# A change to a kernel

A Trainium2 kernel in raw Bass. Each change is traced through the code before it is run; then its result is given, and at the end why.

## The inputs

From the reference program:

~~~python
kernel_name = 'mk_conv_preact_d2_conv_nhwc768_r2_3e757d'
~~~

The reference program's inputs, by name, type and shape:

~~~text
x: float32 [4, 32, 32, 384]
L0_conv_in_proj_w: float32 [384, 384]
L0_conv_conv_w: float32 [192, 1, 3, 3]
L0_conv_conv_b: float32 [192]
L0_conv_x_proj_w: float32 [4, 56, 192]
L0_conv_dt_projs_w: float32 [4, 192, 24]
L0_conv_dt_projs_b: float32 [4, 192]
L0_conv_A_logs: float32 [768, 16]
L0_conv_Ds: float32 [768]
L0_conv_out_norm_g: float32 [192]
L0_conv_out_norm_b: float32 [192]
L0_conv_out_proj_w: float32 [384, 192]
L1_conv_router_w: float32 [4, 384]
L1_conv_router_b: float32 [4]
L1_conv_fc1_w: float32 [4, 96, 384]
L1_conv_fc1_b: float32 [4, 96]
L1_conv_fc2_w: float32 [4, 384, 96]
L1_conv_fc2_b: float32 [4, 384]
~~~

## The kernel

This version passes the check below. Parts that the changes do not touch are left out, as marked.

~~~python
from contextlib import ExitStack
import concourse.bass as bass
from concourse import mybir
F32 = mybir.dt.float32
BF16 = mybir.dt.bfloat16
ALU = mybir.AluOpType
ACT = mybir.ActivationFunctionType
AX_X = mybir.AxisListType.X
P = 128
BATCH = 4
HW = 32
L = HW * HW
C = 384
NC = C // P
GN_GROUPS = 32
DI = 192
HALF = DI - P
N = 16
R = 24
DIRS = 4
KIND = 3
PAIRS = BATCH // 2
TT = L // P
PAD = HW + 2
EXPERTS = 4
HID = 96
BANK = 512
PIECES = 3
PR = 32
KEPT = ("wout", "gam", "bet", "wr", "rb", "w1", "b1", "w2", "b2", "spread", "eyeb")
UNIT = N
GROUP = 2 * UNIT
PROJ = 4
GROUPS = PAIRS * 2 * KIND
RING = 4
CROW_RING = 8
# ... lines 37 to 43 stand in the diff
def need(eng, semaphore, value):
    if isinstance(value, int) and value <= 0:
        return
    eng.wait_ge(semaphore, value)
def neighbours(chunk):
    assert C // GN_GROUPS <= P
    return [c for c in range(NC) if abs(c - chunk) <= 1]
def halves():
    return [slice(q * BANK, (q + 1) * BANK) for q in range(L // BANK)]
def load_unit(sp, d, unit, shared, s, rows):
    bc_row, kind, dts_row, par_row, u_row = rows
    for dst, src, arrived in (
        (unit["dtr"][:, s], d["dts_flat"][bass.ds(dts_row, 1)], "dt_loads"),
        (unit["wdt"][:, s], d["wdt"][bass.ds(par_row, 1)], "dt_loads"),
# ... lines 58 to 64 stand in the diff
def rows_of(g, s):
    po, kind = g // KIND, g % KIND
    k = po % 2 + 2 * s
    return (po * 2 + s) * 2, kind, po * 2 + s, k * KIND + kind, g
def unit_buffers(keep):
    area = keep["area"]
    return dict(
        u=area[:, 0:2],
        dtr=area[0:2 * PR, 2:4],
        bc=area[0:PIECES * PR, 4:6].bitcast(BF16).rearrange("p s (m l) -> p s m l", m=2),
        pick=area[0:PIECES * PR, 6:8].bitcast(BF16),
        wdt=keep["wdt"], par=keep["par"],
    )
def head(nc, d, keep, keep_from, shared):
    with ExitStack() as ctx:
        def sb(name, shape, dt=F32):
            return ctx.enter_context(nc.sbuf_tensor("h_" + name, shape, dt))
        def sem(name):
            return ctx.enter_context(nc.semaphore("h_" + name))
# ... lines 84 to 89 left out
        xt = sb("xt", [P, 2, NC, L])
        xn = sb("xn", [P, 2, NC, L])
        xpad = sb("xpad", [P, KIND, PAD, PAD])
        acc = sb("acc", [P, KIND, L])
        xc = sb("xc", [P, KIND, L])
        xct = sb("xct", [P, KIND, L])
        zt = sb("zt", [P, TT, 2 * DI])
        hi = sb("hi", [2 * PR, 2, L], BF16)
        mid = sb("mid", [2 * PR, 2, L], BF16)
        lo = sb("lo", [2 * PR, 2, L], BF16)
        rest = sb("rest", [2 * PR, 2, L])
        dts = sb("dts", [P, 2, L])
# ... lines 102 to 109 left out
        big = [ctx.enter_context(nc.psum_tensor(f"h_big{i}", [P, L], F32)) for i in range(2)]
        pz = [ctx.enter_context(nc.psum_tensor(f"h_pz{i}", [P, BANK], F32)) for i in range(2)]
        pst = ctx.enter_context(nc.psum_tensor("h_pst", [P, BANK], F32))
# ... lines 113 to 125 left out
        xpad_ready = sem("xpad_ready")
        z_done = sem("z_done")
        z_ready = sem("z_ready")
        z_out = sem("z_out")
        convolved = [sem(f"convolved{kind}") for kind in range(KIND)]
        xc_ready = sem("xc_ready")
        xct_ready = sem("xct_ready")
        u_out = sem("u_out")
        xd_done = sem("xd_done")
        hi_ready = sem("hi_ready")
        rest_ready = sem("rest_ready")
        mid_ready = sem("mid_ready")
# ... lines 138 to 143 stand in the diff
        def use_t(b, c):
            return b * NC + c if b < 3 else b * NC + c + KIND
        def use_x(pair, kind):
            return 3 * NC + kind if pair == 0 else BATCH * NC + KIND + kind
        def use_p(pair, k):
            return BATCH * NC + PAIRS * KIND + xd(pair, k)
        emptied = {}
        for b in range(BATCH):
            for c in range(NC):
                emptied[use_t(b, c)] = (xt_ready, b * NC + c + 1)
        for pair in range(PAIRS):
            for kind in range(KIND):
                emptied[use_x(pair, kind)] = (xpad_ready, pair * KIND + kind + 1)
            for k in range(PROJ):
                emptied[use_p(pair, k)] = (mid_ready, xd(pair, k) + 1)
        @block.sync
        def _(sp):
# ... lines 161 to 171 left out
                if b == 0:
                    weights(gavg=gavg)
                if b == 1:
                    weights(win=win, conv_p=conv_p, wx=wx)
            for b in range(BATCH):
                sp.wait_ge(xt_ready, NC * (b + 1))
                sp.dma_start(d["xt"][b].rearrange("c p l -> p c l"), xt[:, b % 2]).then_inc(xt_out[b], 16)
                if b == 1:
                    for name, src in keep_from.items():
                        sp.dma_start(keep[name][:], src).then_inc(shared["kept_in"], 16)
            for pair in range(PAIRS):
                if pair:
# ... lines 184 to 190 stand in the diff
                    for kind in range(KIND):
                        sp.wait_ge(ready, pair * KIND + kind + 1)
                        sp.dma_start(d["u"][pair, o, kind], t[:, kind]).then_inc(u_out, 16)
                for k in range(PROJ):
                    i, o, m = xd(pair, k), k // 2, k % 2
                    sp.wait_ge(lo_ready, i + 1)
                    for piece, t in enumerate((hi, mid, lo)):
# ... lines 198 to 209 stand in the diff
            def big_for(use):
                if use >= 2:
                    pe.wait_ge(*emptied[use - 2])
                return big[use % 2]
            def transposes(b):
                pe.wait_ge(x_in[b], 16)
                for c in range(NC):
                    buf = big_for(use_t(b, c))
                    for t in range(TT):
                        mm = pe.transpose(buf[:, t * P:(t + 1) * P], xin[b % 2][:, t, c * P:(c + 1) * P], eye[:])
                    mm.then_inc(turned, 1)
            def averages(b, step):
                if b == 0:
                    pe.wait_ge(weights_in["gavg"], 16)
                if step == 0:
# ... lines 225 to 227 left out
                    else:
                        need(pe, std_ready, b)
                else:
                    pe.wait_ge(var_stats, b + 1 if b < 2 else BATCH)
                for co in range(NC):
                    near = neighbours(co)
                    for ci in near:
                        rhs = mv[:, b, ci, 0:1] if step == 0 else chan_var[:, b, ci:ci + 1]
                        col = (b * 2 + step) * NC + co
                        mm = pe.matmul(pst[:, col:col + 1], gavg[:, ci * NC + co], rhs,
                                       start=(ci == near[0]), stop=(ci == near[-1]))
                mm.then_inc((mean_sums, var_sums)[step], 1)
            def in_proj_x(pair):
                pe.wait_ge(xn_ready, 2 * (pair + 1))
                pe.wait_ge(weights_in["win"], 16)
                for kind in range(KIND):
                    buf = big_for(use_x(pair, kind))
                    for q in halves():
                        if kind < 2:
                            for c in range(NC):
                                mm = pe.matmul(buf[:, q], win[:, c, 0:P], xn[:, kind, c, q], start=(c == 0), stop=(c == NC - 1))
                        else:
                            for b in range(2):
                                for c in range(NC):
                                    mm = pe.matmul(buf[b * HALF:(b + 1) * HALF, q], win[:, c, P:DI], xn[:, b, c, q],
                                                   start=(c == 0), stop=(c == NC - 1))
                    mm.then_inc(xh_done, 1)
            def in_proj_z(pair, tiles):
                for t in tiles:
                    i = pair * TT + t
                    need(pe, z_ready, i - 1)
                    for b in range(2):
                        for c in range(NC):
                            mm = pe.matmul(pz[i % 2][:, b * DI:(b + 1) * DI], xn[:, b, c, t * P:(t + 1) * P], win[:, c, DI:C],
                                           start=(c == 0), stop=(c == NC - 1))
                    mm.then_inc(z_done, 1)
            def x_proj(pair, tiles):
                for k in tiles:
                    o, b = k // 2, k % 2
                    src = xct if o else xc
# ... lines 268 to 270 left out
                    rest_rows = slice(b * HALF, (b + 1) * HALF)
                    for q in halves():
                        pe.matmul(buf[:, q], wx[:, 2 * o], src[:, b, q], start=True, stop=False)
                        mm = pe.matmul(buf[:, q], wx[rest_rows, 2 * o + 1], src[rest_rows, 2, q], start=False, stop=True)
                    mm.then_inc(xd_done, 1)
# ... lines 276 to 294 left out
            x_proj(0, range(2, PROJ))
            in_proj_z(1, range(4, TT))
            x_proj(1, range(PROJ))
        @block.scalar
        def _(act):
            def copy_xt(b):
                for c in range(NC):
# ... lines 302 to 305 left out
                    nc.scalar.copy(xt[:, b % 2, c], big[use_t(b, c) % 2][:]).then_inc(xt_ready, 1)
            def root(b):
                act.wait_ge(var_sums, b + 1 if b < 2 else BATCH)
                nc.scalar.activation(std[:, b], pst[:, (b * 2 + 1) * NC:(b * 2 + 2) * NC], ACT.Sqrt,
                                     bias=eps[:]).then_inc(std_ready, 1)
            def fill_xpad(pair, kinds):
                act.wait_ge(borders, 1)
                for kind in kinds:
                    act.wait_ge(xh_done, pair * KIND + kind + 1)
                    need(act, convolved[kind], pair * 9)
                    nc.scalar.copy(xpad[:, kind, 1:HW + 1, 1:HW + 1],
                                   big[use_x(pair, kind) % 2][:].rearrange("p (h w) -> p h w", h=HW)).then_inc(xpad_ready, 1)
            def silu_z(pair, tiles):
                for t in tiles:
                    i = pair * TT + t
                    act.wait_ge(z_done, i + 1)
                    need(act, z_out, 16 * pair)
                    nc.scalar.activation(zt[:, t], pz[i % 2][:, 0:2 * DI], ACT.Silu).then_inc(z_ready, 1)
            def silu_conv(pair, kind):
                act.wait_ge(weights_in["conv_p"], 16)
                act.wait_ge(convolved[kind], (pair + 1) * 9)
                need(act, u_out, U_STORED * pair)
                need(act, xct_ready, KIND * pair)
                need(act, xd_done, PROJ * pair)
                nc.scalar.activation(xc[:, kind], acc[:, kind], ACT.Silu, bias=conv_p[:, kind, 9:10]).then_inc(xc_ready, 1)
            def split(pair, k):
# ... lines 332 to 340 stand in the diff
            copy_xt(1)
            root(0)
            root(1)
            copy_xt(2)
            fill_xpad(0, range(KIND))
            copy_xt(3)
            silu_z(0, range(0, 4))
            silu_conv(0, 0)
            silu_z(0, range(4, 6))
            root(2)
            root(3)
# ... lines 352 to 366 left out
            for k in range(PROJ):
# ... lines 368 to 371 left out
        def convolve(eng, pair, kind, taps=range(9)):
            eng.wait_ge(weights_in["conv_p"], 16)
            eng.wait_ge(xpad_ready, pair * KIND + kind + 1)
            need(eng, xc_ready, (KIND * (pair - 1) + kind + 1) if pair else 0)
# ... lines 376 to 385 left out
        def _(dve):
            chain = ctx.enter_context(nc.semaphore("h_chain"))
# ... lines 388 to 393 left out
            def channel_stats(b):
                for c in range(NC):
                    dve.wait_ge(xt_ready, b * NC + c + 1)
                    for h, q in enumerate(halves()):
                        last = nc.vector.bn_stats(st[:, c, h], xt[:, b % 2, c, q])
                    link(last)
                    last = nc.vector.bn_aggr(mv[:, b, c], st[:, c].rearrange("p a s -> p (a s)"))
                last.then_inc(chan_stats, 1)
# ... lines 402 to 408 left out
            def normalise(b):
                dve.wait_ge(std_ready, b + 1)
                link(nc.vector.reciprocal(rstd[:, b], std[:, b]))
                need(dve, z_done, TT * (b // 2))
                for c in range(NC):
                    last = nc.vector.tensor_scalar(xn[:, b % 2, c], xt[:, b % 2, c], gmean[:, b, c:c + 1],
                                                   rstd[:, b, c:c + 1], ALU.subtract, ALU.mult)
                last.then_inc(xn_ready, 1)
            def split(pair, k):
                i = xd(pair, k)
                dve.wait_ge(hi_ready, i + 1)
                need(dve, lo_ready, max(i - 1, PROJ * pair))
# ... lines 421 to 447 left out
            for k in range(PROJ):
                split(1, k)
        @block.gpsimd
        def _(pool):
            nc.gpsimd.memset(xpad[:], 0.0).then_inc(borders, 1)
            for pair in range(PAIRS):
                for kind in range(KIND):
                    pool.wait_ge(xc_ready, pair * KIND + kind + 1)
                    need(pool, u_out, U_STORED * pair)
                    need(pool, xd_done, PROJ * pair)
                    nc.gpsimd.tensor_copy(xct[:, kind].rearrange("p (w h) -> p h w", w=HW),
                                          xc[:, kind].rearrange("p (h w) -> p h w", h=HW)).then_inc(xct_ready, 1)
                if pair == 0:
                    for k in range(PROJ):
                        lowest(pool, nc.gpsimd.tensor_tensor, k)
def scan(nc, d, keep, ys, shared):
    with ExitStack() as ctx:
        def sb(name, shape, dt=F32):
            return ctx.enter_context(nc.sbuf_tensor("s_" + name, shape, dt))
        def sem(name):
            return ctx.enter_context(nc.semaphore("s_" + name))
        eye = keep["eye"]
        unit_in = unit_buffers(keep)
        bc, pick = unit_in["bc"], unit_in["pick"]
        dtr, wdt, u = unit_in["dtr"], unit_in["wdt"], unit_in["u"]
        par = unit_in["par"]
        amin = sb("amin", [P, 2, N])
        aexp = sb("aexp", [P, 2, N])
        aneg = sb("aneg", [P, 2, N])
        dt_ = sb("dt", [P, 2, L])
        dtu = sb("dtu", [P, 2, L])
        ez, rz, qz = (ys["y1"][:, i] for i in range(3))
        lz = sb("lz", [P, L])
        a = sb("a", [P, RING, L])
        h = sb("h", [P, RING, L])
        hc = sb("hc", [P, HC_RING, L])
        du = sb("du", [P, L])
        crow = sb("crow", [P, CROW_RING, L])
# ... lines 486 to 497 stand in the diff
        hc_ready = sem("hc_ready")
        y_added = sem("y_added")
        y_taken = sem("y_taken")
        z_done = sem("z_done")
        z_taken = sem("z_taken")
        e_ready = sem("e_ready")
        l_ready = sem("l_ready")
        q_ready = sem("q_ready")
        s_ready = sem("s_ready")
        s2_ready = sem("s2_ready")
        s3_ready = sem("s3_ready")
        dt_ready = sem("dt_ready")
        dtu_ready = sem("dtu_ready")
        amin_ready = sem("amin_ready")
        aexp_ready = sem("aexp_ready")
        a_neg_ready = sem("a_neg_ready")
        dsum_ready = sem("dsum_ready")
        skip_ready = sem("skip_ready")
        block = ctx.enter_context(nc.Block())
        def groups(eng, body):
            body(0, False)
            with eng.Fori(1, GROUPS - 1) as g:
                body(g, False)
# ... lines 521 to 537 stand in the diff
            eng.wait_ge(s_ready, unit + 1)
            tt(qz, qz, ez, ALU.add).then_inc(s2_ready, 1)
        def times_u(eng, tt, g, unit, s):
            eng.wait_ge(loads[s], (g + 1) * LOADED)
            eng.wait_ge(dt_ready, unit + 1)
            tt(dtu[:, s], dt_[:, s], u[:, s], ALU.mult).then_inc(dtu_ready, 1)
        @block.sync
# ... lines 545 to 624 stand in the diff
        @block.scalar
        def _(act):
            def take_z(g, s, unit):
# ... lines 628 to 634 stand in the diff
            def exp_z(unit, s):
                act.wait_ge(e_ready, 2 * unit + 1)
                nc.scalar.activation(ez, ez, ACT.Exp, scale=-1.0).then_inc(e_ready, 1)
                act.wait_ge(amin_ready, unit + 1)
                nc.scalar.activation(aexp[:, s], amin[:, s], ACT.Exp).then_inc(aexp_ready, 1)
            def ln_z(unit):
                act.wait_ge(e_ready, 2 * unit + 2)
                nc.scalar.activation(lz[:], ez, ACT.Ln, bias=1.0).then_inc(l_ready, 1)
            def decay(g, j):
                step = g * GROUP + j
                s, n = j // UNIT % 2, j % UNIT
                if n == 0:
                    act.wait_ge(dt_ready, g * 2 + j // UNIT + 1)
# ... lines 648 to 668 stand in the diff
                        take_z(g + s, 1 - s, g * 2 + s + 1)
                    if n == PREP + 1:
                        abs_z(g * 2 + s + 1)
                    if n == PREP + 2:
                        exp_z(g * 2 + s + 1, 1 - s)
                    if n == PREP + 3:
                        ln_z(g * 2 + s + 1)
            act.preload_act_table_set("natural_log_exp_and_others")
            take_z(0, 0, 0)
# ... lines 678 to 685 stand in the diff
        @block.vector
        def _(dve):
            def clamp_a(g, s, unit):
                dve.wait_ge(dt_loads[s], (g + 1) * DT_LOADED)
                nc.vector.tensor_scalar(amin[:, s], par[:, s, 0:N], LOG_MAX, None, ALU.min).then_inc(amin_ready, 1)
            def softplus_1(unit):
                dve.wait_ge(e_ready, 2 * unit + 2)
                nc.vector.tensor_scalar(qz, ez, 1.0, -1.0, ALU.add, ALU.add).then_inc(q_ready, 1)
            def softplus_2(unit, s):
                dve.wait_ge(q_ready, unit + 1)
                dve.wait_ge(l_ready, unit + 1)
                nc.vector.tensor_tensor(qz, lz[:], qz, ALU.subtract).then_inc(s_ready, 1)
                dve.wait_ge(aexp_ready, unit + 1)
                nc.vector.tensor_scalar(aneg[:, s], aexp[:, s], -1.0, None, ALU.mult).then_inc(a_neg_ready, 1)
            def softplus_3(unit):
                dve.wait_ge(s2_ready, unit + 1)
                nc.vector.scalar_tensor_tensor(lz[:], ez, LN2, qz, ALU.mult, ALU.max).then_inc(s3_ready, 1)
            def softplus_4(unit, s):
                dve.wait_ge(s3_ready, unit + 1)
                nc.vector.scalar_tensor_tensor(dt_[:, s], rz, 0.0, lz[:], ALU.max, ALU.add).then_inc(dt_ready, 1)
            def take_y(g):
                dve.wait_ge(y_added, g * GROUP + GROUP)
                dve.wait_ge(skip_ready, g + 1)
                need(dve, y_stored, g * 16)
                nc.vector.tensor_tensor(yout[:], du[:], py[:], ALU.add).then_inc(y_taken, 1)
            def skip_part(g):
                dve.wait_ge(loads[1], (g + 1) * LOADED)
                nc.vector.tensor_tensor(dsum[:], par[:, 1, N + 1:N + 2], par[:, 1, N + 2:N + 3], ALU.add).then_inc(dsum_ready, 1)
                dve.wait_ge(dsum_ready, g + 1)
                need(dve, y_taken, g)
                nc.vector.tensor_scalar(du[:], u[:, 1], dsum[:], None, ALU.mult).then_inc(skip_ready, 1)
            def body(g, last):
                for j in range(GROUP):
                    s, n = j // UNIT, j % UNIT
                    step = g * GROUP + j
                    if n == 0:
                        dve.wait_ge(dtu_ready, g * 2 + s + 1)
                    if j == LAG - 1 and not (isinstance(g, int) and g == 0):
                        take_y(g - 1)
                    if j == GROUP - 1:
# ... lines 726 to 730 left out
                    need(dve, hc_ready, step - RING + 1)
                    f = flow(s)
                    nc.vector.tensor_tensor_scan(h[:, j % RING, f], a[:, j % RING, f], pb[:, j % 2, f], 0.0, ALU.mult, ALU.add)\
                      .then_inc(h_ready, 1)
                    if last and s == 1:
                        continue
                    unit = g * 2 + s + 1
                    if n == PREP:
                        clamp_a(g + s, 1 - s, unit)
                    if n == PREP + 3:
                        softplus_1(unit)
                    if n == PREP + 5:
                        softplus_2(unit, 1 - s)
                    if n == PREP + 7:
                        softplus_3(unit)
                    if n == PREP + 9:
                        softplus_4(unit, 1 - s)
            clamp_a(0, 0, 0)
            softplus_1(0)
            softplus_2(0, 0)
            add_e(dve, nc.vector.tensor_tensor, 0)
            softplus_3(0)
            softplus_4(0, 0)
            times_u(dve, nc.vector.tensor_tensor, 0, 0, 0)
            groups(dve, body)
            add_orientations(dve, nc.vector.tensor_tensor, ys, shared, 0)
            take_y(GROUPS - 1)
        @block.gpsimd
        def _(pool):
            def body(g, last):
                for j in range(GROUP):
# ... lines 762 to 768 stand in the diff
                        continue
                    if n == PREP + 5:
                        add_e(pool, nc.gpsimd.tensor_tensor, g * 2 + s + 1)
                    if n == PREP + 9:
                        times_u(pool, nc.gpsimd.tensor_tensor, g + s, g * 2 + s + 1, 1 - s)
            groups(pool, body)
def add_orientations(eng, tt, ys, shared, pair):
    for kind in range(KIND):
        eng.wait_ge(shared["y0_in"], 16 * (pair + 1))
        eng.wait_ge(shared["y1_in"], 16 * (pair + 1))
        whole = ys["y0"][:, kind].rearrange("p (h w) -> p h w", h=HW)
        tt(whole, whole, ys["y1"][:, kind].rearrange("p (w h) -> p h w", w=HW), ALU.add).then_inc(shared["sum_ready"], 1)
def tail(nc, d, keep, ys, shared):
    with ExitStack() as ctx:
        def sb(name, shape, dt=F32):
            return ctx.enter_context(nc.sbuf_tensor("t_" + name, shape, dt))
        def sem(name):
            return ctx.enter_context(nc.semaphore("t_" + name))
# ... lines 787 to 792 left out
        yg = sb("yg", [P, KIND, L])
# ... lines 794 to 806 left out
        x1 = sb("x1", [P, 2, NC, L])
        xn = sb("xn", [P, 2, NC, L])
# ... lines 809 to 816 left out
        combt = sb("combt", [PIECES * PR, L], BF16)
# ... lines 818 to 822 left out
        big = [ctx.enter_context(nc.psum_tensor(f"t_big{i}", [P, L], F32)) for i in range(2)]
        small = [ctx.enter_context(nc.psum_tensor(f"t_small{i}", [P, BANK], F32)) for i in range(3)]
        stat = ctx.enter_context(nc.psum_tensor("t_stat", [P, BANK], F32))
        y0_in, y1_in, sum_ready = shared["y0_in"], shared["y1_in"], shared["sum_ready"]
# ... lines 827 to 854 left out
        block = ctx.enter_context(nc.Block())
        def stage(b):
            nxt = b + 1 < BATCH
            steps = [("F1", b, 1)]
            steps += [("STA", b + 1)] if nxt else []
            steps += [("CT", b)]
            steps += [("STB", b + 1)] if nxt else []
            steps += [("F1", b, 2), ("SP", b, 0), ("SP", b, 1), ("SP", b, 2)]
            steps += [("LG", b + 1), ("F1", b + 1, 0)] if nxt else []
            steps += [("F2", b, t) for t in range(TT)]
            steps += [("BK", 1, k) for k in range(KIND)] if b == 0 else []
            steps += [("OP", b + 2, c) for c in range(NC)] if b + 2 < BATCH else []
            return steps
# ... lines 868 to 885 left out
        def _(sp):
            sp.dma_start(sz[:].rearrange("p t b c -> p t (b c)"), d["sz"][0]).then_inc(sz_in, 16)
            sp.dma_start(xt[0], d["xt"][0].rearrange("c p l -> p c l")).then_inc(xt_in[0], 16)
            sp.wait_ge(shared["y_stored"], 16 * GROUPS)
            sp.wait_ge(yt_done, TT)
            at = 2 * KIND
            sp.dma_start(y0[:], d["y_flat"][at:at + KIND].rearrange("t p l -> p t l")).then_inc(y0_in, 16)
            sp.dma_start(y1[:], d["y_flat"][at + KIND:at + 2 * KIND].rearrange("t p l -> p t l")).then_inc(y1_in, 16)
# ... lines 894 to 907 left out
        def _(pe):
            def y_to_tokens(pair, t):
                if t == 0:
                    pe.wait_ge(sum_ready, KIND * (pair + 1))
                for kind in range(KIND):
                    mm = pe.transpose(small_of("YT", pair, t)[:, kind * P:(kind + 1) * P], y0[:, kind, t * P:(t + 1) * P], eye[:])
                mm.then_inc(yt_done, 1)
            def gated_back(pair, kind):
                for t in range(TT):
                    if kind == 0:
                        pe.wait_ge(gate_ready, pair * TT + t + 1)
                    mm = pe.transpose(big_of("BK", pair, kind)[:, t * P:(t + 1) * P], gated[:, t, kind], eye[:])
                mm.then_inc(back_done, 1)
            def out_proj(b, c):
                pair, o = b // 2, b % 2
                r = slice(o * HALF, (o + 1) * HALF)
                pe.wait_ge(yg_ready, KIND * (pair + 1))
                for q in halves():
                    buf = big_of("OP", b, c)[:, q]
                    pe.matmul(buf, wout[:, 0, c * P:(c + 1) * P], yg[:, o, q], start=True, stop=False)
                    mm = pe.matmul(buf, wout[r, 1, c * P:(c + 1) * P], yg[r, 2, q], start=False, stop=True)
                mm.then_inc(op_done, 1)
            def average(b, step):
                pe.wait_ge(stats, 2 * b + step + 1)
                need(pe, lg_ready, b)
                for co in range(NC):
                    near = neighbours(co)
                    for ci in near:
                        rhs = mv[:, ci, 0:1] if step == 0 else chan_var[:, ci:ci + 1]
                        col = step * NC + co
                        mm = pe.matmul(stat[:, col:col + 1], gavg[:, ci * NC + co], rhs,
                                       start=(ci == near[0]), stop=(ci == near[-1]))
                mm.then_inc(sums, 1)
            def logits(b):
                pe.wait_ge(xn_ready, b + 1)
                for t in range(TT):
                    for c in range(NC):
                        mm = pe.matmul(stat[:, 64 + t * EXPERTS:64 + (t + 1) * EXPERTS], xn[:, b % 2, c, t * P:(t + 1) * P], wr[:, c],
                                       start=(c == 0), stop=(c == NC - 1))
                mm.then_inc(lg_done, 1)
            def first_layer(b, j):
                for q in halves():
                    for c in range(NC):
                        mm = pe.matmul(big_of("F1", b, j)[:, q], w1[:, c, j * P:(j + 1) * P], xn[:, b % 2, c, q],
                                       start=(c == 0), stop=(c == NC - 1))
                mm.then_inc(f1_done, 1)
            def turn_weights(b):
                pe.wait_ge(comb_ready, b + 1)
                buf = small_of("CT", b)[:].bitcast(BF16)
                for t in range(TT):
                    mm = pe.transpose(buf[0:PIECES * PR, t * P:(t + 1) * P], parts[:, t].rearrange("p a r -> p (a r)"), eyeb[:])
                mm.then_inc(ct_done, 1)
            def spread_weights(b, j):
                pe.wait_ge(small_taken, little.index(("CT", b)) + 1)
                for q in halves():
                    mm = pe.matmul(big_of("SP", b, j)[:, q], spread[:, j * P:(j + 1) * P], combt[0:PR, q], start=True, stop=True)
                mm.then_inc(sp_done, 1)
            def second_layer(b, t):
# ... lines 966 to 973 left out
                for c in range(NC):
                    mm = pe.matmul(ps[:, c * P:(c + 1) * P], x1[:, b % 2, c, tok], eye[:], start=False, stop=(c == NC - 1),
                                   skip_group_check=True)
                mm.then_inc(f2_done, 1)
# ... lines 978 to 987 left out
        def _(act):
            def take_yt(pair):
                for t in range(TT):
                    act.wait_ge(yt_done, pair * TT + t + 1)
                    need(act, gate_ready, TT * pair)
                    src = small_of("YT", pair, t)
                    nc.scalar.copy(yt[:, t, :, 0:P], src[:, 0:2 * P].rearrange("p (b c) -> p b c", b=2))
                    nc.scalar.copy(yt[:, t, :, P:DI], src[:, 2 * P:3 * P].rearrange("p (b c) -> p b c", b=2)).then_inc(small_taken, 1)
            def root_ln(pair):
                act.wait_ge(ln_stat, pair + 1)
                nc.scalar.activation(ln_r[:], ln_mv[:, :, :, 1], ACT.Sqrt, bias=eps[:]).then_inc(ln_std, 1)
            def take_back(pair):
                need(act, op_done, 2 * NC * pair)
                for kind in range(KIND):
                    act.wait_ge(back_done, pair * KIND + kind + 1)
                    nc.scalar.copy(yg[:, kind], big_of("BK", pair, kind)[:]).then_inc(yg_ready, 1)
            def root(b):
                act.wait_ge(sums, 2 * b + 2)
                nc.scalar.activation(std[:], stat[:, NC:2 * NC], ACT.Sqrt, bias=eps[:]).then_inc(std_ready, 1)
# ... lines 1007 to 1009 left out
            def gelu(b, j):
                act.wait_ge(f1_done, NC * b + j + 1)
                if j == 0:
                    need(act, f2_done, TT * b)
                    act.wait_ge(x1_ready, 2 * NC)
                nc.scalar.activation(hid[:, j], big_of("F1", b, j)[:], ACT.Gelu, bias=b1[:, j:j + 1]).then_inc(gelu_ready, 1)
            def take_weights(b):
                act.wait_ge(ct_done, b + 1)
                nc.scalar.copy(combt[:], small_of("CT", b)[0:PIECES * PR].bitcast(BF16)).then_inc(small_taken, 1)
            def take_out(b, tiles):
                for t in tiles:
                    i = b * TT + t
                    act.wait_ge(f2_done, i + 1)
                    need(act, out_stored[i % 4], 16 * (i // 4))
                    nc.scalar.copy(out[:, i % 4], small_of("F2", b, t)[:, 0:C]).then_inc(small_taken, 1)
# ... lines 1025 to 1050 left out
        def _(pool):
            def gate(pair):
                pool.wait_ge(sz_in, 16 * (pair + 1))
                need(pool, back_done, KIND * pair)
# ... lines 1055 to 1060 left out
            add_orientations(pool, nc.gpsimd.tensor_tensor, ys, shared, 1)
            gate(1)
        @block.vector
        def _(dve):
            chain = ctx.enter_context(nc.semaphore("t_chain"))
# ... lines 1066 to 1070 left out
            V = nc.vector
            def ln_stats(pair):
                for t in range(TT):
                    dve.wait_ge(small_taken, little.index(("YT", pair, t)) + 1)
                    for b in range(2):
                        last = V.bn_stats(ln_st[:, t, b], yt[:, t, b])
                link(last)
                for t in range(TT):
                    for b in range(2):
                        last = V.bn_aggr(ln_mv[:, t, b], ln_st[:, t, b])
                last.then_inc(ln_stat, 1)
            def ln_apply(pair):
                dve.wait_ge(ln_stat, pair + 1)
                for part in range(2):
                    tiles = range(part * TT // 2, (part + 1) * TT // 2)
                    for t in tiles:
                        for b in range(2):
                            last = V.scalar_tensor_tensor(yt[:, t, b], yt[:, t, b], ln_mv[:, t, b, 0:1], gam[:], ALU.subtract, ALU.mult)
                    link(last)
# ... lines 1090 to 1092 left out
                    for t in tiles:
                        for b in range(2):
                            last = V.scalar_tensor_tensor(yt[:, t, b], yt[:, t, b], ln_r[:, t, b:b + 1], bet[:], ALU.mult, ALU.add)
                        last.then_inc(yln, 1)
            def residual(b, c):
                dve.wait_ge(xt_in[b], 16)
                need(dve, f2_done, TT * (b - 1))
# ... lines 1100 to 1102 left out
                for h, q in enumerate(halves()):
                    last = V.bn_stats(st[:, c, h], x1[:, b % 2, c, q])
                link(last)
                last = V.bn_aggr(mv[:, c], st[:, c].rearrange("p a s -> p (a s)"))
                if c == NC - 1:
                    last.then_inc(stats, 1)
# ... lines 1109 to 1115 left out
            def normalise(b):
                dve.wait_ge(std_ready, b + 1)
                link(V.reciprocal(rstd[:], std[:]))
                need(dve, f1_done, NC * (b - 1))
                for c in range(NC):
                    last = V.tensor_scalar(xn[:, b % 2, c], x1[:, b % 2, c], gmean[:, c:c + 1], rstd[:, c:c + 1], ALU.subtract, ALU.mult)
                last.then_inc(xn_ready, 1)
            def route(b):
# ... lines 1124 to 1147 left out
                need(dve, ct_done, b)
# ... lines 1149 to 1197 left out
def kept(nc, ctx, d):
    def sb(name, shape, dt=F32):
        return ctx.enter_context(nc.sbuf_tensor("k_" + name, shape, dt))
# ... lines 1201 to 1205 left out
        spread=sb("spread", [PR, C], BF16),
    )
    keep["area"] = sb("area", [P, 2 * 4, L])
    keep["wdt"] = sb("wdt", [2 * PR, 2, P])
    keep["par"] = sb("par", [P, 2, N + 3])
    from_dram = dict(wout=d["wout"], gam=d["ln_g"].partition_broadcast(P), bet=d["ln_b"].partition_broadcast(P), wr=d["wr"],
                     rb=d["rb"].partition_broadcast(P), w1=d["w1"], b1=d["b1"], w2=d["w2"], b2=d["b2"], spread=d["spread"],
                     eyeb=d["eyeb"])
    return keep, from_dram
def bass_vision_mamba_moe(nc, x, eye, win, wx, gavg, conv_p, pick, wdt, par, wout, ln_g, ln_b, wr, rb, w1, b1, w2, b2, spread, eyeb, out):
    def scratch(name, shape, dt=F32):
        return nc.dram_tensor("scratch_" + name, shape, dt, kind="Internal").ap()
# ... lines 1218 to 1223 stand in the diff
        out=out.rearrange("b h w c -> b (h w) c"),
# ... lines 1225 to 1230 stand in the diff
        keep, keep_from = kept(nc, ctx, d)
        def sem(name):
            return ctx.enter_context(nc.semaphore(name))
        shared = dict(
            kept_in=sem("kept_in"),
            dt_loads=[sem(f"dt_loads{i}") for i in range(2)],
            loads=[sem(f"loads{i}") for i in range(2)],
            y_stored=sem("y_stored"), y0_in=sem("y0_in"), y1_in=sem("y1_in"),
            sum_ready=sem("sum_ready"),
        )
        head(nc, d, keep, keep_from, shared)
        def sb(name, shape):
            return ctx.enter_context(nc.sbuf_tensor("y_" + name, shape, F32))
        ys = dict(y0=sb("y0", [P, KIND, L]), y1=sb("y1", [P, KIND, L]), yout=sb("yout", [P, L]))
        scan(nc, d, keep, ys, shared)
        tail(nc, d, keep, ys, shared)
def lay_out(np, a):
# ... lines 1248 to 1258 left out
    for r in range(2):
# ... lines 1260 to 1262 left out
        for rows in (slice(0, HALF), slice(HALF, P)):
            wx[:, 1, rows, r * PR:(r + 1) * PR] = w[:, P:, R:]
            wx[:, 1, rows, (2 + r) * PR:(2 + r) * PR + R] = w[:, P:, 0:R]
# ... lines 1266 to 1271 left out
    pick = np.zeros((KIND, PIECES, 2, N, N, P), f)
    for kind in range(KIND):
        for b in range(2):
            cols = slice(0, P) if kind == b else slice(b * HALF, (b + 1) * HALF) if kind == 2 else slice(0, 0)
            for n in range(N):
                pick[kind, :, b, n, n, cols] = 1
    o["pick"] = pick.reshape(KIND, PIECES * PR, N * P).astype(np.dtype("bfloat16"))
    wdt = np.zeros((DIRS, KIND, 2 * PR, P), f)
    dw = a["L0_conv_dt_projs_w"].transpose(0, 2, 1)
    wdt[:, 0, 0:R] = dw[:, :, 0:P]
    wdt[:, 1, PR:PR + R] = dw[:, :, 0:P]
    wdt[:, 2, 0:R, 0:HALF] = dw[:, :, P:]
    wdt[:, 2, PR:PR + R, HALF:] = dw[:, :, P:]
    o["wdt"] = wdt.reshape(DIRS * KIND, 2 * PR, P)
    par = np.zeros((DIRS, KIND, P, N + 3), f)
    logs = a["L0_conv_A_logs"].reshape(DIRS, DI, N)
    skips = a["L0_conv_Ds"].reshape(DIRS, DI)
    for k in range(DIRS):
        par[k, :, :, 0:N] = by_kind(logs[k].T)
        par[k, :, :, N] = by_kind(a["L0_conv_dt_projs_b"][k])
        par[k, :, :, N + 1] = by_kind(skips[k % 2])
        par[k, :, :, N + 2] = by_kind(skips[k % 2 + 2])
    o["par"] = par.reshape(DIRS * KIND, P, N + 3)
# ... lines 1295 to 1311 left out
_INS = ["x", "eye", "win", "wx", "gavg", "conv_p", "pick", "wdt", "par", "wout", "ln_g", "ln_b", "wr", "rb", "w1", "b1", "w2",
# ... lines 1313 to 1331 left out
~~~

## The check

Each version is built for the chip and then run in the instruction-level simulator with its race detector on. The run must end, and the outputs must be finite and agree with the reference within bounds. A version can fail by a data race, a semaphore race, a deadlock, NaN or inf, wrong values, a read of memory that it has not written, or a refusal by the build. The simulator fills memory that was never written with NaN and refuses most reads of bytes that still belong to an earlier tile.

## Change 1, to the kernel above

~~~diff
--- before.py
+++ after.py
@@ -37,7 +37,6 @@
 HC_RING = 8
 LAG = 5
 AHEAD = 2
-C_AHEAD = 3
 PREP = 3
 LN2 = 0.693147
 LOG_MAX = 80.0
@@ -58,7 +57,6 @@
         (unit["par"][:, s], d["par"][bass.ds(par_row, 1)], "dt_loads"),
         (unit["u"][:, s], d["u_flat"][bass.ds(u_row, 1)], "loads"),
         (unit["bc"][:, s, 0], d["bc_flat"][bass.ds(bc_row, 1)], "loads"),
-        (unit["bc"][:, s, 1], d["bc_flat"][bass.ds(bc_row + 1, 1)], "loads"),
         (unit["pick"][:, s], d["pick"][bass.ds(kind, 1)], "loads"),
     ):
         sp.dma_start(dst, src.rearrange("a p l -> p (a l)")).then_inc(shared[arrived][s], 16)
@@ -138,6 +136,7 @@
         lo_ready = sem("lo_ready")
         bc_out = [sem(f"bc_out{i}") for i in range(2)]
         U_STORED = 16 * 2 * KIND
+        STORES = 16 * (4 + 2)
         block = ctx.enter_context(nc.Block())
         def xd(pair, k):
             return pair * PROJ + k
@@ -184,7 +183,7 @@
                     sp.wait_ge(turned, NC * BATCH)
                     sp.wait_ge(u_out, U_STORED)
                     for i in range(2):
-                        sp.wait_ge(bc_out[i], 16 * 4 * PROJ // 2)
+                        sp.wait_ge(bc_out[i], STORES * PROJ // 2)
                     load_unit(sp, d, unit_buffers(keep), shared, 0, rows_of(0, 0))
                 store_z(pair)
                 for o, (t, ready) in enumerate(((xc, xc_ready), (xct, xct_ready))):
@@ -198,12 +197,14 @@
                         at = piece * PR + m * N
                         sp.dma_start(d["bc"][pair, o, :, at:at + N], t[:, i % 2]).then_inc(bc_out[i % 2], 16)
                     sp.dma_start(d["dts"][pair, o, :, m * PR:(m + 1) * PR], dts[2 * PR:P, i % 2]).then_inc(bc_out[i % 2], 16)
+                    for r in range(2):
+                        sp.dma_start(d["c"][pair, o, r, m], dts[r * PR + N:(r + 1) * PR, i % 2]).then_inc(bc_out[i % 2], 16)
             for b in range(BATCH):
                 sp.wait_ge(xt_out[b], 16)
             sp.wait_ge(z_out, 16 * PAIRS)
             sp.wait_ge(u_out, U_STORED * PAIRS)
             for i in range(2):
-                sp.wait_ge(bc_out[i], 16 * 4 * PAIRS * PROJ // 2)
+                sp.wait_ge(bc_out[i], STORES * PAIRS * PROJ // 2)
         @block.tensor
         def _(pe):
             pe.wait_ge(weights_in["eye"], 16)
@@ -332,9 +333,9 @@
                 i = xd(pair, k)
                 src = big[use_p(pair, k) % 2]
                 act.wait_ge(xd_done, i + 1)
-                need(act, bc_out[i % 2], 16 * 4 * (i // 2))
+                need(act, bc_out[i % 2], STORES * (i // 2))
                 nc.scalar.copy(hi[:, i % 2], src[0:2 * PR, :]).then_inc(hi_ready, 1)
-                nc.scalar.copy(dts[2 * PR:P, i % 2], src[2 * PR:P, :])
+                nc.scalar.copy(dts[:, i % 2], src[:])
                 act.wait_ge(rest_ready, i + 1)
                 nc.scalar.copy(mid[:, i % 2], rest[:, i % 2]).then_inc(mid_ready, 1)
             copy_xt(0)
@@ -486,12 +487,11 @@
         dsum = sb("dsum", [P, 1])
         yout = ys["yout"]
         pb = ctx.enter_context(nc.psum_tensor("s_pb", [P, 2, L], F32))
-        pc = ctx.enter_context(nc.psum_tensor("s_pc", [P, L], F32))
+        pz = ctx.enter_context(nc.psum_tensor("s_pz", [P, L], F32))
         py = ctx.enter_context(nc.psum_tensor("s_py", [P, L], F32))
         dt_loads, loads, y_stored = shared["dt_loads"], shared["loads"], shared["y_stored"]
         b_row = sem("b_row")
-        c_row = sem("c_row")
-        crow_ready = sem("crow_ready")
+        crow_in = [sem(f"crow_in{i}") for i in range(CROW_RING)]
         a_ready = sem("a_ready")
         b_ready = sem("b_ready")
         h_ready = sem("h_ready")
@@ -521,17 +521,6 @@
             body(GROUPS - 1, True)
         def prepares(n, s, last):
             return n == PREP and not (last and s == 1)
-        def c_steps(j, last):
-            s, n = j // UNIT, j % UNIT
-            steps = [j + C_AHEAD]
-            if not (last and s == 1):
-                if n == PREP:
-                    steps = []
-                elif n in (PREP + 1, PREP + 2):
-                    steps = [j + C_AHEAD - 1]
-                elif n == PREP + 3:
-                    steps = [j + C_AHEAD - 1, j + C_AHEAD]
-            return [i for i in steps if not (last and i >= GROUP)]
         def flow(s):
             return slice(None, None, -1) if s else slice(None)
         def add_e(eng, tt, unit):
@@ -545,80 +534,79 @@
         def _(sp):
             load_unit(sp, d, unit_in, shared, 1, rows_of(0, 1))
             sp.wait_ge(shared["kept_in"], 16 * len(KEPT))
-            with sp.Fori(1, GROUPS) as g:
-                rows = [[sp.snap(v) for v in rows_of(g, s)] for s in range(2)]
-                last_y = sp.snap(g - 1)
-                steps = [sp.snap(g * GROUP - GROUP + (s + 1) * UNIT) for s in range(2)]
-                for s in range(2):
-                    sp.wait_ge(h_ready, steps[s])
-                    sp.wait_ge(c_row, steps[s])
-                    if s == 1:
-                        sp.wait_ge(skip_ready, g)
-                    load_unit(sp, d, unit_in, shared, s, rows[s])
-                sp.wait_ge(y_taken, g)
-                sp.dma_start(d["y_flat"][bass.ds(last_y, 1)].rearrange("a p l -> p (a l)"), yout[:]).then_inc(y_stored, 16)
+            def load_crow(g, j):
+                s, n = j // UNIT, j % UNIT
+                step = g * GROUP + j
+                need(sp, hc_ready, step - CROW_RING + 1)
+                kind = g % KIND
+                for half, m in enumerate((kind * (2 - kind), (kind + 1) // 2)):
+                    row = (((g // KIND) * 2 + s) * 2 + m) * N + n
+                    sp.dma_start(crow[half * HALF:(half + 1) * HALF, j % CROW_RING],
+                                 d["c_flat"][bass.ds(row, 1)].rearrange("a l -> (a l)").partition_broadcast(HALF))\
+                      .then_inc(crow_in[j % CROW_RING], 16)
+            def load_next(g, s):
+                sp.wait_ge(h_ready, g * GROUP - GROUP + (s + 1) * UNIT)
+                if s == 1:
+                    sp.wait_ge(skip_ready, g)
+                load_unit(sp, d, unit_in, shared, s, rows_of(g, s))
+            def store_y(g):
+                sp.wait_ge(y_taken, g + 1)
+                sp.dma_start(d["y_flat"][bass.ds(g, 1)].rearrange("a p l -> p (a l)"), yout[:]).then_inc(y_stored, 16)
+            for g in range(GROUPS):
+                first, last = g == 0, g == GROUPS - 1
+                for j in range(GROUP):
+                    if j == CROW_RING and not first:
+                        load_next(g, 1)
+                    if j == CROW_RING + 6 and not first:
+                        store_y(g - 1)
+                    if j == UNIT + CROW_RING + 1 and not last:
+                        load_next(g + 1, 0)
+                    load_crow(g, j)
             sp.wait_ge(y_stored, 16 * (GROUPS - 1))
             sp.dma_start(ys["y0"][:], d["y_flat"][0:KIND].rearrange("t p l -> p t l")).then_inc(shared["y0_in"], 16)
             sp.wait_ge(dt_ready, 2 * GROUPS)
             sp.dma_start(ys["y1"][:], d["y_flat"][KIND:2 * KIND].rearrange("t p l -> p t l")).then_inc(shared["y1_in"], 16)
             sp.wait_ge(y_taken, GROUPS)
             sp.dma_start(d["y_flat"][bass.ds(GROUPS - 1, 1)].rearrange("a p l -> p (a l)"), yout[:]).then_inc(y_stored, 16)
-        DT_LOADED, LOADED = 16 * 3, 16 * 4
+        DT_LOADED, LOADED = 16 * 3, 16 * 3
         @block.tensor
         def _(pe):
             def dt_product(g, s):
                 pe.wait_ge(dt_loads[s], (g + 1) * DT_LOADED)
                 for q in halves():
-                    mm = pe.matmul(pc[:, q], wdt[:, s], dtr[:, s, q], start=True, stop=True)
+                    mm = pe.matmul(pz[:, q], wdt[:, s], dtr[:, s, q], start=True, stop=True)
                 mm.then_inc(z_done, 1)
-            def add_y(g, j, between=None):
+            def add_y(g, j):
                 step = g * GROUP + j
                 n = j % GROUP
                 pe.wait_ge(hc_ready, step + 1)
                 if n == 0:
                     need(pe, y_taken, g)
-                for i, q in enumerate(halves()):
-                    if i and between is not None:
-                        spread_c(g, between)
+                for q in halves():
                     mm = pe.matmul(py[:, q], eye[:], hc[:, n % HC_RING, q], start=(n == 0), stop=(n == GROUP - 1))
                 mm.then_inc(y_added, 1)
-            def spread_c(g, j, last=False):
-                step = g * GROUP + j
-                s, n = j // UNIT % 2, j % UNIT
-                if n == 0:
-                    pe.wait_ge(loads[s], (g + 1 + j // GROUP) * LOADED)
-                need(pe, crow_ready, step)
-                if n == PREP + C_AHEAD and not (last and s == 1):
-                    pe.wait_ge(z_taken, g * 2 + j // UNIT + 2)
-                for q in halves():
-                    mm = pe.matmul(pc[:, q], pick[:, s, n * P:(n + 1) * P], bc[:, s, 1, q], start=True, stop=True)
-                mm.then_inc(c_row, 1)
             def body(g, last):
                 first = isinstance(g, int) and g == 0
                 for j in range(GROUP):
                     s, n = j // UNIT, j % UNIT
                     step = g * GROUP + j
                     need(pe, h_ready, step - 1)
+                    if n == 0:
+                        pe.wait_ge(loads[s], (g + 1) * LOADED)
                     for q in halves():
                         mm = pe.matmul(pb[:, j % 2, q], pick[:, s, n * P:(n + 1) * P], bc[:, s, 0, q], start=True, stop=True)
                     mm.then_inc(b_row, 1)
-                    rows = c_steps(j, last)
                     if j >= LAG:
-                        add_y(g, j - LAG, rows[0] if len(rows) == 2 else None)
+                        add_y(g, j - LAG)
                     elif not first:
                         if j < LAG - 1:
                             add_y(g, j - LAG)
                     if prepares(n, s, last):
-                        pe.wait_ge(crow_ready, step + C_AHEAD)
+                        pe.wait_ge(z_taken, g * 2 + s + 1)
                         dt_product(g + s, 1 - s)
                     if j == LAG - 2 and not first:
                         add_y(g, -1)
-                    for c in rows[-1:]:
-                        spread_c(g, c, last)
             dt_product(0, 0)
-            pe.wait_ge(z_taken, 1)
-            for j in range(C_AHEAD):
-                spread_c(0, j)
             groups(pe, body)
             for j in range(GROUP - LAG, GROUP):
                 add_y(GROUPS - 1, j)
@@ -628,7 +616,7 @@
                 act.wait_ge(z_done, unit + 1)
                 act.wait_ge(dt_loads[s], (g + 1) * DT_LOADED)
                 need(act, dt_ready, unit)
-                nc.scalar.activation(rz, pc[:], ACT.Identity, bias=par[:, s, N:N + 1]).then_inc(z_taken, 1)
+                nc.scalar.activation(rz, pz[:], ACT.Identity, bias=par[:, s, N:N + 1]).then_inc(z_taken, 1)
             def abs_z(unit):
                 act.wait_ge(z_taken, unit + 1)
                 nc.scalar.activation(ez, rz, ACT.Abs).then_inc(e_ready, 1)
@@ -648,21 +636,11 @@
                     act.wait_ge(a_neg_ready, g * 2 + j // UNIT + 1)
                 need(act, h_ready, step - RING + 1)
                 nc.scalar.activation(a[:, j % RING], dt_[:, s], ACT.Exp, scale=aneg[:, s, n:n + 1]).then_inc(a_ready, 1)
-            def take_c(g, j):
-                step = g * GROUP + j
-                need(act, hc_ready, step - CROW_RING + 1)
-                act.wait_ge(c_row, step + 1)
-                nc.scalar.copy(crow[:, j % CROW_RING], pc[:]).then_inc(crow_ready, 1)
             def body(g, last):
                 for j in range(GROUP):
                     s, n = j // UNIT, j % UNIT
-                    rows = c_steps(j, last)
-                    for c in rows[:-1]:
-                        take_c(g, c)
                     if not (last and j + AHEAD >= GROUP):
                         decay(g, j + AHEAD)
-                    for c in rows[-1:]:
-                        take_c(g, c)
                     if last and s == 1:
                         continue
                     if n == PREP:
@@ -678,8 +656,6 @@
             abs_z(0)
             exp_z(0, 0)
             ln_z(0)
-            for j in range(C_AHEAD):
-                take_c(0, j)
             for j in range(AHEAD):
                 decay(0, j)
             groups(act, body)
@@ -762,7 +738,7 @@
                     s, n = j // UNIT, j % UNIT
                     step = g * GROUP + j
                     pool.wait_ge(h_ready, step + 1)
-                    pool.wait_ge(crow_ready, step + 1)
+                    pool.wait_ge(crow_in[j % CROW_RING], 32 * (g * (GROUP // CROW_RING) + j // CROW_RING + 1))
                     need(pool, y_added, step - HC_RING + 1)
                     nc.gpsimd.tensor_tensor(hc[:, j % HC_RING], h[:, j % RING], crow[:, j % CROW_RING], ALU.mult).then_inc(hc_ready, 1)
                     if last and s == 1:
@@ -1218,6 +1194,7 @@
     bc = scratch("bc", (PAIRS, 2, 2 * 2, PIECES * PR, L), BF16)
     dts = scratch("dts", (PAIRS, 2, 2, 2 * PR, L))
     u = scratch("u", (PAIRS, 2, KIND, P, L))
+    c_rows = scratch("c", (PAIRS, 2, 2, 2, N, L))
     d = dict(
         x=x.rearrange("b h w c -> b (h w) c"), eye=eye, win=win, wx=wx, gavg=gavg, conv_p=conv_p, pick=pick, wdt=wdt,
         par=par, wout=wout, ln_g=ln_g, ln_b=ln_b, wr=wr, rb=rb, w1=w1, b1=b1, w2=w2, b2=b2, spread=spread, eyeb=eyeb,
@@ -1225,6 +1202,7 @@
         xt=scratch("xt", (BATCH, NC, P, L)), sz=scratch("sz", (PAIRS, P, TT, 2 * DI)),
         bc=bc, dts=dts, u=u, y_flat=scratch("y", (GROUPS, P, L)),
         bc_flat=bc.rearrange("a o m r l -> (a o m) r l"), dts_flat=dts.rearrange("a o s r l -> (a o s) r l"),
+        c=c_rows, c_flat=c_rows.rearrange("a o r m n l -> (a o r m n) l"),
         u_flat=u.rearrange("a o t p l -> (a o t) p l"),
     )
     with ExitStack() as ctx:
~~~

### Trace

1. The diff, in order.
- `C_AHEAD` goes. `load_unit` loses the C half of `bc`, so `loads` takes three DMAs.
- Head: `STORES = 16 * (4 + 2)`, two added DMAs per projection from `dts` to `d["c"]` on `bc_out`, and changed waits on `bc_out`.
- Head ACT: the `dts` copy widens from rows 64:128 to all 128.
- Scan: PSUM `pc` becomes `pz`; `c_row` and `crow_ready` give way to eight `crow_in`; `c_steps` goes.
- SP: its loop becomes static, with `load_crow`, `load_next` and `store_y`. `LOADED` becomes 48.
- PE: `spread_c` goes, a `loads` wait is added, and the wait before `dt_product` is now on `z_taken`.
- ACT: `take_c` goes. Pool waits on `crow_in`. DRAM gains `c_rows`.

2. Head counts. Each projection stores hi, mid, lo, dts and two C blocks: 6 × 16 = 96 = `STORES`. Each parity has two projections per pair, so the mid wait is 96·4//2 = 192 and the final wait is 96·2·4//2 = 384. ACT reuse for i=2 needs 96·1, which is the stores of i=0. These agree.

3. Do the C rows hold C? `wx[:, 1, rows, r * PR:(r + 1) * PR] = w[:, P:, R:]` puts 16 B then 16 C columns at r·32, so C lies in partitions 16:32 and 48:64. `dts[r * PR + N:(r + 1) * PR, i % 2]` is exactly that, [16, L] into `d["c"][pair, o, r, m]`, also [16, L]. The widened copy writes those partitions under the name `dts`. The stores wait `lo_ready`. The `dts` copy sits on ACT before `mid`, whose increment leads to `lo_ready`; the Trainium skill's PSUM page says the ACT queue is strict FIFO. Rows 64:128 reached DRAM by the same chain.

4. Row arithmetic. `c_flat` flattens (pair, o, r, m, n), and `(((g // KIND) * 2 + s) * 2 + m) * N + n` matches with g//3 = pair·2+o and r = s. Batches for the two halves: kind 0 gives (0, 0), kind 1 gives (1, 1), kind 2 gives (0, 1). That equals the `cols` rule of `pick`. The source becomes [L] and is broadcast to 64 partitions; the destination is [64, L]. A source may repeat, and the DMA touches SBUF and DRAM only.

5. Does widening the `dts` copy disturb PSUM? `nc.scalar.copy(dts[:, i % 2], src[:])` now reads quadrants 0 and 1 of `big`, right after `hi_ready` rises. DVE's `split` waits on `hi_ready` and then makes `rest`; its reading line is left out. If it reads `src[0:64]`, two engines read the same bank × quadrant unordered, which the Trainium skill's PSUM page lists as a collision on the chip even for two reads. Before the change the ACT rows were 64:128, hence other quadrants. No write is involved, so the values stand. Whether the simulator's detector counts two reads is not settled by any printed line. This stays open as the main risk. PE's reuse of `big` waits `mid_ready`, after both readers (ACT in order, DVE through `rest_ready`).

6. The `crow` ring. Slot j%8, step t: SP waits `hc_ready` ≥ t−7, so the product of step t−8 has read the slot. Two DMAs give 32. Pool at g=0, j=0 waits 32·1; at j=8, 32·2; at g=1, j=0, 32·(4+0+1) = 160, after four loads in group 0; at g=11, j=31, 32·(44+3+1) = 1536, which is 48 loads. Can a later load fill an earlier wait? No: the next load on a slot follows the product that met the earlier wait. An expression with a constant on its left already exists as `2 * unit + 1`.

7. `load_unit` counts. `loads` gets u, bc and pick: 48. `dt_loads` keeps three. PE formerly waited for `loads` inside `spread_c`; the new `if n == 0: pe.wait_ge(loads[s], (g + 1) * LOADED)` stands before the B matmul reads `pick` and `bc`. The `m=1` half of `bc` has no reader left.

8. Overwrites by `load_next`. For (1, 0), SP waits `h_ready` ≥ 16: scan step 15 is done, so B matmuls of s=0 are done, and `dtr`, `par` and `u` of s=0 were consumed before those scans through `dt_ready` and `dtu_ready`. For (g, 1) it waits `h_ready` ≥ 32g and `skip_ready` ≥ g, after `skip_part(g-1)` has read `u[:, 1]` and `par[:, 1]`. The removed `c_row` wait guarded only `spread_c`'s reads.

9. Is there a cycle through the one SP queue? At g=1, SP reaches `load_next(1, 1)` after `load_crow(1, 7)`, which needs `hc_ready` ≥ 32. Product 31 needs h 31 and `y_added` ≥ 24. PE's `dt_product(1, 1)` at j=3 blocks for this load, but `add_y` of step 23 was issued long before. Then `store_y(0)` at j=14 needs `take_y(0)` at DVE j=4, which needs `add_y(1, -1)` after that `dt_product`: available. Crow 13 needs products through step 5 of the group, which follow.

10. `load_next(g+1, 0)` at j=25 comes after crow 24, needing `hc_ready` ≥ 32g+17, so product 16. PE and DVE block for this load at j=19. Product 16 needs h 16 and `y_added` through step 8 of the group, issued at PE j=13. No cycle. For g=11 the load is skipped; the last `store_y` there is g=10, giving 11 stores, matching `16 * (GROUPS - 1)`.

11. `pz`. `dt_product` for unit u writes both banks after `z_taken` ≥ u: at g=0, s=0 that is 1, set by `take_z(0, 0, 0)`. At s=1 it is 2. ACT waits `z_done` ≥ u+1. PE rewrites only after ACT's read. PSUM stays at 4 + 2 + 2 banks.

12. Removed ACT work. `decay` keeps `need(act, h_ready, step - RING + 1)`, and Pool's product still waits `h_ready`. DVE's `h` ring waits `hc_ready`. None leaned on `crow_ready`.

13. Weighing. Counts, rows and ring order close, and no cycle was found. The riskiest new access in the scan, the broadcast load into `crow`, closes by `need(sp, hc_ready, step - CROW_RING + 1)` and the 32-step waits. What remains is the wider ACT read of `big` beside DVE, a possible bank conflict of two reads whose second line is unseen. The forecast is a pass, with a bank conflict as the chief alternative.

Verdict before the run: it passes the check (chance of passing: 66 in 100).

### Result

The version failed with a data race.

~~~text
PsumBankConflict: PSUM bank conflict (core 0): DVE READ(h_big0) and the earlier Activation READ(h_big0) both use PSUM bank 0, partitions 0-31, and nothing orders them: the earlier instruction is Activation instruction #35 and engine DVE is only synchronized with Activation instructions through #34.
Prior Instruction I-681 : ACT TensorCopy out=[dt.float32@h_dts_set:[[2048, 128], [1, 1024]]] in=[dt.float32@h_big0_set:[[1024, 128], [1, 1024]]] 
Current Instruction I-973 : DVE TensorTensor wait:S[h_hi_ready]>=1 out=[dt.float32@h_rest_set:[[2048, 64], [1, 1024]]] in=[dt.float32@h_big0_set:[[1024, 64], [1, 1024]], dt.bfloat16@h_hi_set:[[2048, 64], [1, 1024]]] op=AluOpType.subtract  update:S[h_rest_ready]++1
~~~

## Trying a fix

Step 5 named this collision: ACT #35 is the widened `dts` copy, while DVE's subtract into `rest`, released by `h_hi_ready`, knows ACT only through #34, the `hi` copy. Both ACT reads must precede that increment; copying `dts` first supplies this without another wait.

~~~diff
--- before.py
+++ after.py
@@ -335,6 +335,6 @@
                 act.wait_ge(xd_done, i + 1)
                 need(act, bc_out[i % 2], STORES * (i // 2))
+                nc.scalar.copy(dts[:, i % 2], src[:])
                 nc.scalar.copy(hi[:, i % 2], src[0:2 * PR, :]).then_inc(hi_ready, 1)
-                nc.scalar.copy(dts[:, i % 2], src[:])
                 act.wait_ge(rest_ready, i + 1)
                 nc.scalar.copy(mid[:, i % 2], rest[:, i % 2]).then_inc(mid_ready, 1)
~~~

The in-order ACT queue now puts the `dts` read before the increment of `hi_ready` that DVE awaits, so the two reads of `big` are ordered. The `bc_out` wait still guards `dts`, and `mid_ready` and `lo_ready` still follow the copy. No count, wait or buffer changes. The remaining risk is a hidden fault in the new `crow` loads or the static SP queue, whose counts and ordering close on a second walk. Chance of passing: 85 in 100.

The patched version passed the check.

The run confirms that the new order passes the whole check; the patched version was not run on a chip. The patch cures the fault, but rows 64:128 now also precede `hi_ready`, although their quadrants need no order against DVE's subtract. "Both ACT reads must precede that increment" is too strong: waiting `rest_ready` before the `dts` copy would order them too.

## Why change 1 failed

The Trainium skill's PSUM page forbids two engines in one bank × 32-partition quadrant at once, two reads included. Before the change the trailing ACT copy read rows 64:128, other quadrants than DVE's rows 0:64. On a chip, the page measured ScalarE read with VectorE read as `PSUM_COLLISION` on 20 of 20 executes, mostly with wrong data. This kernel itself was not run on a chip.

The trace in hindsight. Step 5 named the right engines, buffer and quadrants, then left the case open: "Whether the simulator's detector counts two reads is not settled by any printed line". It had just cited the page that counts reads against reads. Its sentence "No write is involved, so the values stand" is false by that same page, under which colliding readers mostly get wrong data. Step 13 then wrongly forecast a pass, with this only as "the chief alternative".

The DVE line was not printed, but its source was likely from the printed parts: DVE waits for `hi_ready`, `rest` has shape `[2 * PR, 2, L]`, and before the change only rows 64:128 reached `dts`. The unsplit fp32 rows 0:64 were therefore to be expected in `big`; the message confirms that DVE reads them there.

The counts in steps 2, 6, 9 and 10 recount correctly, and the patched version shares that code.

To carry over. When a copy out of PSUM is widened to more partitions, list the 32-partition quadrants it newly touches and any other engine that can access them with no order against it, such as one released by an increment placed before the copy; a read beside a read in one bank × quadrant still needs an order.
